# A change to a kernel

A Trainium2 kernel in Tile. Each change is traced through the code before it is run; then its result is given, and at the end why.

## The inputs

From the reference program:

~~~python
kernel_name = 'mk_conv_seq_d4_conv_nhwc256_015a15'
~~~

The reference program's inputs, by name, type and shape:

~~~text
x: float32 [4, 64, 256, 256]
L0_conv_z: float32 [1, 256, 33]
L0_conv_Xw1: float32 [33, 64]
L0_conv_Xb1: float32 [64]
L0_conv_Xw2: float32 [64, 64]
L0_conv_Xb2: float32 [64]
L0_conv_Xw3: float32 [64, 64]
L0_conv_Xb3: float32 [64]
L0_conv_Xwo: float32 [64, 64]
L0_conv_Xfreq: float32 [1, 64]
L0_conv_Yw1: float32 [33, 64]
L0_conv_Yb1: float32 [64]
L0_conv_Yw2: float32 [64, 64]
L0_conv_Yb2: float32 [64]
L0_conv_Yw3: float32 [64, 64]
L0_conv_Yb3: float32 [64]
L0_conv_Ywo: float32 [64, 64]
L0_conv_Yfreq: float32 [1, 64]
L0_conv_bias: float32 [64]
L1_conv_z: float32 [1, 256, 33]
L1_conv_Xw1: float32 [33, 64]
L1_conv_Xb1: float32 [64]
L1_conv_Xw2: float32 [64, 64]
L1_conv_Xb2: float32 [64]
L1_conv_Xw3: float32 [64, 64]
L1_conv_Xb3: float32 [64]
L1_conv_Xwo: float32 [64, 64]
L1_conv_Xfreq: float32 [1, 64]
L1_conv_Yw1: float32 [33, 64]
L1_conv_Yb1: float32 [64]
L1_conv_Yw2: float32 [64, 64]
L1_conv_Yb2: float32 [64]
L1_conv_Yw3: float32 [64, 64]
L1_conv_Yb3: float32 [64]
L1_conv_Ywo: float32 [64, 64]
L1_conv_Yfreq: float32 [1, 64]
L1_conv_bias: float32 [64]
L2_conv_v: float32 [2, 1, 1, 256, 256]
L2_conv_conv_w: float32 [2, 64, 64]
L2_conv_tau: float32 [2, 1, 1, 256, 256]
L3_conv_z: float32 [1, 256, 33]
L3_conv_Xw1: float32 [33, 64]
L3_conv_Xb1: float32 [64]
L3_conv_Xw2: float32 [64, 64]
L3_conv_Xb2: float32 [64]
L3_conv_Xw3: float32 [64, 64]
L3_conv_Xb3: float32 [64]
L3_conv_Xwo: float32 [64, 64]
L3_conv_Xfreq: float32 [1, 64]
L3_conv_Yw1: float32 [33, 64]
L3_conv_Yb1: float32 [64]
L3_conv_Yw2: float32 [64, 64]
L3_conv_Yb2: float32 [64]
L3_conv_Yw3: float32 [64, 64]
L3_conv_Yb3: float32 [64]
L3_conv_Ywo: float32 [64, 64]
L3_conv_Yfreq: float32 [1, 64]
L3_conv_bias: float32 [64]
~~~

## The kernel

This version passes the check below.

~~~python
import math
import numpy as np
import concourse.bass as bass
import concourse.tile as tile
from concourse import mybir
from concourse._compat import with_exitstack
F32 = mybir.dt.float32
F32R = mybir.dt.float32r
AF = mybir.ActivationFunctionType
ALU = mybir.AluOpType
PSUM = bass.MemoryType.PSUM
DRAM = bass.MemoryType.DRAM
B, C, S, EMB, ORD = 4, 64, 256, 33, 64
P = 128
ROW = S + P
GT = 8
BUFS = {"res": 1, "y": 3, "co": 2}
INV_2PI = float(np.float32(1.0 / (2.0 * math.pi)))
MAGIC = float(1.5 * 2.0**23)
C1 = 6.28125
C2 = 2028.0 / 2.0**20
C3 = float(np.float32(2.0 * math.pi - C1 - C2))
PI_IN = float(np.nextafter(np.float32(math.pi), np.float32(0)))
def ap(t, offset, dims):
    return bass.AP(tensor=t.tensor, offset=t.offset + offset, ap=dims)
@with_exitstack
def conv_seq_kernel(ctx, tc, x, fz, fw, bias, decay, haar, haar_row, factors, vt, taut, wmix, out):
    nc = tc.nc
    const = ctx.enter_context(tc.tile_pool(name="const", bufs=1))
    dram = ctx.enter_context(tc.tile_pool(name="dram", bufs=1, space=DRAM))
    hbt = const.tile([P, P], F32, name="hbt")
    hb = const.tile([P, P], F32R, name="hb")
    hrow = const.tile([P, 2, P], F32, name="hrow")
    nc.sync.dma_start(hbt, haar[0])
    nc.sync.dma_start(hrow, haar_row)
    hsinv, ident = hrow[:, 0, :], hrow[:, 1, :]
    wb = const.tile([P, 2, P], F32, name="wb")
    nc.vector.memset(wb, 0.0)
    for r in range(2):
        nc.sync.dma_start(wb[r * C : (r + 1) * C, r, :], wmix)
    bsb = const.tile([P, 3, C], F32, name="bsb")
    nc.sync.dma_start(bsb, ap(bias, 0, [[0, P], [C, 3], [1, C]]))
    scales = dram.tile([S // 4 // GT, P, 2, GT, 16], F32, name="scales")
    pads = [dram.tile([C, 2, ROW], F32, name=f"pad{layer}") for layer in range(3)]
    with tc.tile_pool(name="filt", bufs=2) as fp, tc.tile_pool(name="fps", bufs=4, space=PSUM) as fps:
        signs = fp.tile([P, P], F32, name="signs", bufs=1)
        nc.sync.dma_start(signs, haar[1])
        nc.scalar.copy(hb, signs)
        vts = fp.tile([P, 2, S // 4, 16], F32, name="vts", bufs=1)
        nc.scalar.dma_start(vts[:, 0], vt)
        nc.scalar.dma_start(vts[:, 1], taut)
        fac = fp.tile([P, 2, S // 4, 16], F32, name="fac", bufs=1)
        nc.scalar.dma_start(fac, factors)
        dsb = fp.tile([C, S], F32, name="dsb", bufs=1)
        nc.sync.dma_start(dsb, decay)
        zs, ws = [], []
        for layer in range(3):
            z = fp.tile([EMB, S + 2 * ORD], F32, name=f"z{layer}", tag="z", bufs=3)
            nc.sync.dma_start(z, fz[layer])
            w = fp.tile([ORD, 2, 3 * ORD + 4], F32, name=f"w{layer}", tag="w", bufs=3)
            nc.sync.dma_start(w, fw[layer])
            zs.append(z)
            ws.append(w)
        cur = {}
        both = [(layer, axis) for layer in range(3) for axis in range(2)]
        for step in range(3):
            for layer, axis in both:
                z, w = zs[layer], ws[layer]
                ps = fps.tile([ORD, S], F32, name=f"fp{step}_{layer}_{axis}", tag="fps")
                if step == 0:
                    nc.tensor.matmul(ps, z[:, S + axis * ORD : S + (axis + 1) * ORD], z[:, :S], start=True, stop=True)
                else:
                    nc.tensor.matmul(
                        ps, w[:, axis, (step - 1) * ORD : step * ORD], cur[layer, axis], start=True, stop=True
                    )
                par = 3 * ORD
                u = fp.tile([ORD, S], F32, name=f"u{step}_{layer}_{axis}", tag="u", bufs=3)
                nc.vector.tensor_scalar(
                    u, ps, w[:, axis, par + step : par + step + 1], w[:, axis, par + 3 : par + 4], ALU.add, ALU.mult
                )
                k = fp.tile([ORD, S], F32, name=f"k{step}_{layer}_{axis}", tag="k", bufs=3)
                nc.vector.tensor_scalar(k, u, INV_2PI, MAGIC, ALU.mult, ALU.add)
                nc.vector.tensor_scalar(k, k, -MAGIC, None, ALU.add)
                for c in (C1, C2, C3):
                    nc.vector.scalar_tensor_tensor(u, k, -c, u, ALU.mult, ALU.add)
                nc.vector.tensor_scalar(u, u, PI_IN, -PI_IN, ALU.min, ALU.max)
                h = fp.tile([ORD, S], F32, name=f"h{step}_{layer}_{axis}", tag="h", bufs=12)
                nc.scalar.activation(h, u, AF.Sin)
                cur[layer, axis] = h
        for layer, axis in both:
            w = ws[layer]
            ps = fps.tile([C, S], F32, name=f"fo_{layer}_{axis}", tag="fps")
            nc.tensor.matmul(ps, w[:, axis, 2 * ORD : 3 * ORD], cur[layer, axis], start=True, stop=True)
            f = fp.tile([C, ROW], F32, name=f"f_{layer}_{axis}", tag="f")
            nc.vector.memset(f[:, S:], 0.0)
            nc.vector.scalar_tensor_tensor(
                f[:, :S], ps, 1.0 / (2 * S) if axis == 0 else 1.0, dsb, ALU.mult, ALU.mult
            )
            nc.sync.dma_start(pads[layer][:, axis, :], f)
        for i in range(2):
            nc.vector.tensor_mul(vts[:, i], vts[:, i], fac[:, i])
            nc.sync.dma_start(
                scales[:, :, i].rearrange("n p g j -> p n (g j)"), vts[:, i].rearrange("p (n g) j -> p n (g j)", g=GT)
            )
    zpool = ctx.enter_context(tc.tile_pool(name="zpool", bufs=1))
    tp = ctx.enter_context(tc.tile_pool(name="toep", bufs=5))
    io = ctx.enter_context(tc.tile_pool(name="io", bufs=2))
    mx = ctx.enter_context(tc.tile_pool(name="mx", bufs=2))
    psm = ctx.enter_context(tc.tile_pool(name="psm", bufs=4, space=PSUM))
    psx = ctx.enter_context(tc.tile_pool(name="psx", bufs=2, space=PSUM))
    z = zpool.tile([P, 2, S, C], F32, name="z")
    sd = zpool.tile([P, 8, 2, 2, P], F32, name="sd")
    keep = [dram.tile([C, P, 2, 2, P], F32, name=f"keep{b}") for b in range(B)]
    coef = [dram.tile([2, C, P, S], F32, name=f"coef{b}") for b in range(B)]
    late = dram.tile([C, P, 2, S], F32, name="late")
    def toeplitz(layer, c, name):
        t = tp.tile([P, 2, S], F32, name=name, tag="toep")
        nc.sync.dma_start(t, ap(pads[layer], c * 2 * ROW, [[1, P], [ROW, 2], [1, S]]))
        return t
    def bank(name):
        return psm.tile([P, 2, S], F32, name=name, tag="mm")
    def contract(ps, src, t):
        for m in range(2):
            nc.tensor.matmul(ps[:, m, :], src[:, 0, m * P : (m + 1) * P], t[:, ::-1], start=True, stop=False)
            nc.tensor.matmul(ps[:, m, P:], src[:, 1, m * P : (m + 1) * P], t[:, : P - 1 : -1], start=False, stop=True)
    def first(b, st, key, layer, new):
        def run(c):
            s = st[c]
            ps = bank(f"p{new}_{b}_{c}")
            contract(ps, s[key], s[layer][:, 0, :])
            a = io.tile([P, 2, S], F32, name=f"{new}_{b}_{c}", tag="mid")
            nc.scalar.copy(a, ps)
            s[new] = a
        return run
    def second(b, st, key, layer, res, new, tag, ahead=None):
        def run(c):
            s = st[c]
            if ahead is not None:
                s[ahead] = toeplitz(ahead, c, f"t{ahead}_{b}_{c}")
            ps = bank(f"p{new}_{b}_{c}")
            contract(ps, s[key], s[layer][:, 1, :])
            y = io.tile([P, 2, S], F32, name=f"{new}_{b}_{c}", tag=tag, bufs=BUFS[tag])
            nc.vector.scalar_tensor_tensor(y, s[res], bsb[:, layer, c : c + 1], ps, ALU.mult, ALU.add)
            s[new] = y
        return run
    def butterfly(b):
        d = mx.tile([P, 2, C], F32, name=f"bfly_{b}", tag="mag")
        nc.vector.tensor_sub(d, z[:, :, 0, :], z[:, :, 1, :])
        nc.vector.tensor_add(z[:, :, 0, :], z[:, :, 0, :], z[:, :, 1, :])
        nc.vector.tensor_copy(z[:, :, 1, :], d)
    events = []
    def at(tick, place, run, unit):
        events.append((tick, place, len(events), run, unit))
    def stream(stages, ticks):
        for unit, tick in enumerate(ticks):
            for s, stage in enumerate(stages):
                if stage is not None:
                    at(tick + s, -s, stage, unit)
    def convolutions(b, ticks):
        st = {}
        def load(c):
            xt = io.tile([P, 2, S], F32, name=f"x_{b}_{c}", tag="in", bufs=4)
            nc.sync.dma_start(xt, x[b, c].rearrange("(k p) w -> p k w", p=P))
            st[c] = {"x": xt, 0: toeplitz(0, c, f"t0_{b}_{c}")}
        last_second = second(b, st, "a1", 1, "y0", "y1", "res")
        def pairs(c):
            last_second(c)
            v = st.pop(c)["y1"].rearrange("p k (w e) -> p k w e", e=2)
            t = sd[:, c % 8]
            nc.vector.tensor_add(t[:, :, 0, :], v[:, :, :, 0], v[:, :, :, 1])
            nc.vector.tensor_sub(t[:, :, 1, :], v[:, :, :, 0], v[:, :, :, 1])
            nc.scalar.dma_start(keep[b][c], t)
        def levels(steps):
            def run(n):
                t = sd[:, n % 2 * 4 : n % 2 * 4 + 4]
                for step in steps:
                    v = t[:, :, :, 0, :].rearrange("p c k (w e) -> p (c k) w e", e=2 * step)
                    even, odd = v[:, :, :, 0], v[:, :, :, step]
                    nc.vector.tensor_sub(odd, even, odd)
                    nc.vector.scalar_tensor_tensor(even, even, 2.0, odd, ALU.mult, ALU.subtract)
            return run
        def down(c):
            ps = bank(f"pz_{b}_{c}")
            flat = "p k w -> p (k w)"
            nc.tensor.matmul(
                ps.rearrange(flat), hbt, sd[:, c % 8].rearrange("p k e w -> p (k e w)"), start=True, stop=True
            )
            t = io.tile([P, 2, S], F32, name=f"co_{b}_{c}", tag="co", bufs=BUFS["co"])
            nc.scalar.copy(t, ps)
            nc.sync.dma_start(coef[b][:, c].rearrange("k p w -> p k w"), t)
        stream(
            [load, first(b, st, "x", 0, "a0"), second(b, st, "a0", 0, "x", "y0", "y", ahead=1), first(b, st, "y0", 1, "a1"), pairs],
            ticks,
        )
        for n in range(C // 4):
            end = ticks[4 * n + 3] + 4
            for s, steps in enumerate([(1,), (2, 4), (8, 16, 32, 64)]):
                at(end + 1 + s, 1, levels(steps), n)
            for j in range(4):
                at(end + 4 + j, 2, down, 4 * n + j)
        return ticks[-1] + 11
    def mixing(b, start, n_act):
        st = {}
        def load(g):
            f = mx.tile([P, 2, S], F32, name=f"f_{b}_{g}", tag="f", bufs=3)
            nc.sync.dma_start(f, coef[b].rearrange("k c p w -> (k c) p w")[:, 2 * g : 2 * g + 2])
            st[g] = {"f": f}
            if g % GT == 0:
                t = mx.tile([P, 2, GT, 16], F32, name=f"vt_{b}_{g}", tag="vt")
                nc.sync.dma_start(t, scales[g // GT])
                st["vt", g // GT] = t
        def scale(g, i):
            return st["vt", g // GT][:, i, g % GT, :]
        def over(g, i, n):
            return scale(g, i)[:, :n].unsqueeze(2).to_broadcast([P, n, C])
        def mix(g):
            f = st[g]["f"]
            ps = psx.tile([P, 2, 2, S], F32, name=f"px_{b}_{g}", tag="mix")
            for q in range(2):
                for h in range(2):
                    nc.tensor.matmul(
                        ps[:, h, q, :],
                        f[:, q, h * P : (h + 1) * P],
                        wb.rearrange("p r n -> p (r n)"),
                        start=True,
                        stop=True,
                    )
            if g == 0:
                one, two = ps[:, :, 0, :P], ps[:, :, 0, P:]
                d = mx.tile([P, 2, P], F32, name=f"d_{b}", tag="mag")
                nc.vector.tensor_copy(d, two)
                nc.vector.tensor_sub(two, one, d)
                nc.vector.tensor_add(one, one, d)
            f4 = mx.tile([P, 16, C], F32, name=f"f4_{b}_{g}", tag="f4")
            px = ps.rearrange("p h q (r i o) -> p (h q r i) o", r=2, i=2)
            n = 16 - n_act
            nc.vector.tensor_tensor(f4[:, :n], px[:, :n], over(g, 0, n), ALU.mult)
            for j in range(n, 16):
                nc.scalar.mul(f4[:, j], px[:, j], scale(g, 0)[:, j : j + 1])
            st[g]["f4"] = f4
        def shrink(g):
            f4 = st[g]["f4"]
            mag = mx.tile([P, 16, C], F32, name=f"mag_{b}_{g}", tag="mag")
            nc.scalar.activation(mag, f4, AF.Abs)
            nc.scalar.activation(f4, f4, AF.Sign)
            nc.vector.tensor_sub(mag, mag, over(g, 1, 16))
            st[g]["mag"] = mag
        def signed(g):
            mag = st[g]["mag"]
            nc.vector.scalar_tensor_tensor(mag, mag, 0.0, st[g]["f4"], ALU.max, ALU.mult)
        def add(g):
            parts = st.pop(g)["mag"].rearrange("p (h r i) o -> p h r i o", h=2, i=2)
            nc.vector.tensor_add(z[:, :, 4 * g : 4 * g + 4, :], parts[:, :, :, 0, :], parts[:, :, :, 1, :])
        for g in range(S // 4):
            at(start + g - 2, 0, load, g)
            for s, stage in enumerate([mix, shrink, signed, add]):
                at(start + g + s, -1 - s, stage, g)
    def inverse(b, start, put_off):
        st = {}
        def fetch(c):
            if c == 0:
                butterfly(b)
            r = mx.tile([P, 2, 2, P], F32, name=f"r_{b}_{c}", tag="f", bufs=3)
            nc.sync.dma_start(r, keep[b][c])
            a = mx.tile([P, 2, 2, P], F32, name=f"zc_{b}_{c}", tag="mag")
            nc.scalar.copy(a, z[:, :, :, c].rearrange("p h (i k) -> p h k i", k=2))
            st[c] = {"r": r, "z": a}
        def rows(c):
            a = st[c]["z"]
            ps = psm.tile([P, 2, 2, P], F32, name=f"pw_{b}_{c}", tag="mm")
            for m in range(2):
                nc.tensor.matmul(ps[:, m, 0, :], a[:, 0, m, :], hsinv, start=True, stop=True)
                nc.tensor.transpose(ps[:, m, 1, :], a[:, 1, m, :], ident)
            w = mx.tile([P, 2, 2, 2, P], F32R, name=f"w_{b}_{c}", tag="f4")
            nc.scalar.copy(w[:, 0], ps)
            nc.vector.tensor_tensor(w[:, 1], ps, w[:, 0].bitcast(F32), ALU.subtract)
            st[c]["w"] = w
            if not put_off:
                st[c][2] = toeplitz(2, c, f"t2_{b}_{c}")
        def cols(c):
            ps = psm.tile([P, 2, 2, P], F32, name=f"pu_{b}_{c}", tag="mm")
            flat = "p m e w -> p (m e w)"
            for i in range(2):
                nc.tensor.matmul(
                    ps.rearrange(flat), hb, st[c]["w"][:, i].rearrange(flat), start=(i == 0), stop=(i == 1)
                )
            t = io.tile([P, 2, 2, P], F32, name=f"t_{b}_{c}", tag="res", bufs=BUFS["res"])
            nc.vector.scalar_tensor_tensor(t, st[c]["r"], 0.5, ps, ALU.mult, ALU.add)
            u = io.tile([P, 2, S], F32, name=f"u_{b}_{c}", tag="y", bufs=BUFS["y"])
            v = u.rearrange("p m (w e) -> p m w e", e=2)
            nc.vector.tensor_add(v[:, :, :, 0], t[:, :, 0, :], t[:, :, 1, :])
            nc.vector.tensor_sub(v[:, :, :, 1], t[:, :, 0, :], t[:, :, 1, :])
            st[c]["u"] = u
        stages = [None, fetch, rows, cols]
        if put_off:
            stages.append(lambda c: nc.scalar.dma_start(late[c], st.pop(c)["u"]))
        else:
            stages += last(b, st)
        stream(stages, range(start - 1, start - 1 + C))
    def last(b, st):
        return [
            first(b, st, "u", 2, "a3"),
            second(b, st, "a3", 2, "u", "y3", "co"),
            lambda c: nc.scalar.dma_start(out[b, c].rearrange("(k p) w -> p k w", p=P), st.pop(c)["y3"]),
        ]
    def convolution(b, ticks):
        st = {}
        def load(c):
            u = io.tile([P, 2, S], F32, name=f"v_{b}_{c}", tag="in", bufs=4)
            nc.sync.dma_start(u, late[c])
            st[c] = {"u": u, 2: toeplitz(2, c, f"t2_{b}_{c}")}
        stream([load, *last(b, st)], ticks)
    def spread(begin, end, n=C):
        return [begin + i * (end - begin - 1) // (n - 1) for i in range(n)]
    groups = S // 4
    ready = convolutions(0, range(C))
    ahead = C
    start = ready + 3
    for b in range(B):
        mixing(b, start, 8 if b + 1 < B else 6)
        end = start + groups + 3
        if b + 1 < B:
            ticks = spread(ahead, end + 2)
            if b == B - 2:
                ticks = spread(ahead, end, 44) + spread(end, end + 49, 20)
            ready = convolutions(b + 1, ticks)
        else:
            convolution(b - 1, spread(start - 2, end + 2))
        inverse(b, end, put_off=b == B - 2)
        start = max(end + C, ready + 3)
        ahead = start - 3
    for _, _, _, stage, unit in sorted(events, key=lambda e: e[:3]):
        stage(unit)
def _haar_order():
    down = np.zeros((P, 2), np.int64)
    for q in range(2):
        down[0, q] = q
        n = 1
        while n < P:
            down[n : 2 * n, q] = 2 * n + q * n + np.arange(n)
            n *= 2
    local = np.zeros(P, np.int64)
    n = 1
    while n < P:
        length = P // n
        local[length // 2 :: length] = n + np.arange(n)
        n *= 2
    along = np.concatenate([local, P + np.arange(P)])
    return down.reshape(-1), along, local
def _haar_local():
    h = np.zeros((P, P))
    h[0] = 1.0 / 16.0
    n = 1
    while n < P:
        length = P // n
        for i in range(n):
            h[n + i, i * length : i * length + length // 2] = length**-0.5
            h[n + i, i * length + length // 2 : (i + 1) * length] = -(length**-0.5)
        n *= 2
    return h.astype(np.float32)
def _decay():
    t = np.linspace(0.0, 1.0, S)
    deltas = np.linspace(math.log(0.01) / 1.5, math.log(0.01) / 0.3, C)
    return np.exp(-t[None, :] * np.abs(deltas)[:, None]).astype(np.float32)[:, ::-1].copy()
def kernel(**inputs):
    import concourse.bacc as _bacc
    from concourse.bass_utils import run_bass_kernel_spmd as _run
    g = {k: np.asarray(v) for k, v in inputs.items()}
    def lay(a):
        return np.ascontiguousarray(a)
    layers = ("L0", "L1", "L3")
    fz, fw = [], []
    for n in layers:
        fz.append(np.concatenate([g[f"{n}_conv_z"][0, ::-1].T, g[f"{n}_conv_Xw1"], g[f"{n}_conv_Yw1"]], axis=1))
        axes = []
        for a in "XY":
            axes.append(
                np.concatenate(
                    [g[f"{n}_conv_{a}{w}"] for w in ("w2", "w3", "wo")]
                    + [g[f"{n}_conv_{a}{v}"].reshape(ORD, 1) for v in ("b1", "b2", "b3", "freq")],
                    axis=1,
                )
            )
        fw.append(np.stack(axes, axis=1))
    down, along, level = _haar_order()
    def coefficients(a):
        a = a.reshape(2, S, S)[:, down][:, :, along]
        return lay(a.reshape(2, S // 4, 4, 2, P).transpose(4, 1, 3, 2, 0).reshape(P, S // 4, 16))
    local = _haar_local()
    half = (local * np.where(np.arange(P) == 0, math.sqrt(2.0), 1.0)[:, None]).astype(np.float32)
    scaled = (half * np.float32(math.sqrt(0.5)))[level]
    rows = np.repeat(np.abs(local).max(axis=1), 2).reshape(1, S // 4, 1, 4, 1)
    factors = np.stack(
        [
            (rows * np.stack([first, np.full(P, second)], axis=1).reshape(P, 1, 2, 1, 1) * np.ones((1, 2))).reshape(
                P, S // 4, 16
            )
            for first, second in ((np.abs(scaled).max(axis=1), 0.5), (np.ones(P), math.sqrt(0.5)))
        ],
        axis=1,
    ).astype(np.float32)
    arrays = {
        "x": lay(g["x"]),
        "fz": lay(np.stack(fz)),
        "fw": lay(np.stack(fw)),
        "bias": lay(np.stack([g[f"{n}_conv_bias"] for n in layers])),
        "decay": _decay(),
        "haar": lay(np.stack([local.T, np.sign(local)])),
        "haar_row": lay(np.stack([scaled, np.eye(P, dtype=np.float32)], axis=1)),
        "factors": lay(factors),
        "vt": coefficients(g["L2_conv_v"]),
        "taut": coefficients(g["L2_conv_tau"]),
        "wmix": lay(g["L2_conv_conv_w"].transpose(2, 0, 1).reshape(C, 2 * C)),
    }
    nc = _bacc.Bacc("TRN2", target_bir_lowering=False, num_devices=1)
    args = [
        nc.dram_tensor(f"in_{n}", a.shape, mybir.dt.from_np(a.dtype), kind="ExternalInput").ap()
        for n, a in arrays.items()
    ]
    args.append(nc.dram_tensor("out_y", (B, C, S, S), F32, kind="ExternalOutput").ap())
    with tile.TileContext(nc) as tc:
        conv_seq_kernel(tc, *args)
    r = _run(nc, [{f"in_{n}": a for n, a in arrays.items()}], core_ids=[0])
    return r.results[0]["out_y"]
~~~

## The check

Each version is built for the chip and then run in the instruction-level simulator with its race detector on. The run must end, and the outputs must be finite and agree with the reference within bounds. A version can fail by a data race, a semaphore race, a deadlock, NaN or inf, wrong values, a read of memory that it has not written, or a refusal by the build. The simulator fills memory that was never written with NaN and refuses most reads of bytes that still belong to an earlier tile. Tile gives a tile its slot at its first write; tiles of one tag take their slots in the order in which the code first writes them, while other ready work may be reordered; a deadlock over slots is found when the kernel is built. The race detector takes semaphore waits and drains, with what follows from them, as order. Queue order serves between TensorE's matmuls and transposes, except in the row-tile case below; on another engine it does not order a compute instruction's write after an earlier compute instruction's read, whatever the distance. It also counts as data races, when nothing orders them, two engines on one PSUM bank and 32-partition quadrant, reads included; two matmuls from different row tiles of one tiling mode into one bank and quadrant; and two Pool instructions in which different Q7 cores both read or both write the same 16 partitions, the cores being counted from each operand's start partition. A wait on an engine's compute instruction covers its earlier compute instructions. Most reads of SBUF or PSUM bytes last written under another tensor's name are refused, padding included.

## Change 1, to the kernel above

~~~diff
--- before.py
+++ after.py
@@ -28,94 +28,90 @@
     nc = tc.nc
     const = ctx.enter_context(tc.tile_pool(name="const", bufs=1))
     dram = ctx.enter_context(tc.tile_pool(name="dram", bufs=1, space=DRAM))
-    hbt = const.tile([P, P], F32, name="hbt")
-    hb = const.tile([P, P], F32R, name="hb")
-    hrow = const.tile([P, 2, P], F32, name="hrow")
-    nc.sync.dma_start(hbt, haar[0])
-    nc.sync.dma_start(hrow, haar_row)
-    hsinv, ident = hrow[:, 0, :], hrow[:, 1, :]
-    wb = const.tile([P, 2, P], F32, name="wb")
-    nc.vector.memset(wb, 0.0)
-    for r in range(2):
-        nc.sync.dma_start(wb[r * C : (r + 1) * C, r, :], wmix)
-    bsb = const.tile([P, 3, C], F32, name="bsb")
-    nc.sync.dma_start(bsb, ap(bias, 0, [[0, P], [C, 3], [1, C]]))
-    scales = dram.tile([S // 4 // GT, P, 2, GT, 16], F32, name="scales")
-    pads = [dram.tile([C, 2, ROW], F32, name=f"pad{layer}") for layer in range(3)]
-    with tc.tile_pool(name="filt", bufs=2) as fp, tc.tile_pool(name="fps", bufs=4, space=PSUM) as fps:
-        signs = fp.tile([P, P], F32, name="signs", bufs=1)
-        nc.sync.dma_start(signs, haar[1])
-        nc.scalar.copy(hb, signs)
-        vts = fp.tile([P, 2, S // 4, 16], F32, name="vts", bufs=1)
-        nc.scalar.dma_start(vts[:, 0], vt)
-        nc.scalar.dma_start(vts[:, 1], taut)
-        fac = fp.tile([P, 2, S // 4, 16], F32, name="fac", bufs=1)
-        nc.scalar.dma_start(fac, factors)
-        dsb = fp.tile([C, S], F32, name="dsb", bufs=1)
-        nc.sync.dma_start(dsb, decay)
-        zs, ws = [], []
-        for layer in range(3):
-            z = fp.tile([EMB, S + 2 * ORD], F32, name=f"z{layer}", tag="z", bufs=3)
-            nc.sync.dma_start(z, fz[layer])
-            w = fp.tile([ORD, 2, 3 * ORD + 4], F32, name=f"w{layer}", tag="w", bufs=3)
-            nc.sync.dma_start(w, fw[layer])
-            zs.append(z)
-            ws.append(w)
-        cur = {}
-        both = [(layer, axis) for layer in range(3) for axis in range(2)]
-        for step in range(3):
-            for layer, axis in both:
-                z, w = zs[layer], ws[layer]
-                ps = fps.tile([ORD, S], F32, name=f"fp{step}_{layer}_{axis}", tag="fps")
-                if step == 0:
-                    nc.tensor.matmul(ps, z[:, S + axis * ORD : S + (axis + 1) * ORD], z[:, :S], start=True, stop=True)
-                else:
-                    nc.tensor.matmul(
-                        ps, w[:, axis, (step - 1) * ORD : step * ORD], cur[layer, axis], start=True, stop=True
-                    )
-                par = 3 * ORD
-                u = fp.tile([ORD, S], F32, name=f"u{step}_{layer}_{axis}", tag="u", bufs=3)
-                nc.vector.tensor_scalar(
-                    u, ps, w[:, axis, par + step : par + step + 1], w[:, axis, par + 3 : par + 4], ALU.add, ALU.mult
-                )
-                k = fp.tile([ORD, S], F32, name=f"k{step}_{layer}_{axis}", tag="k", bufs=3)
-                nc.vector.tensor_scalar(k, u, INV_2PI, MAGIC, ALU.mult, ALU.add)
-                nc.vector.tensor_scalar(k, k, -MAGIC, None, ALU.add)
-                for c in (C1, C2, C3):
-                    nc.vector.scalar_tensor_tensor(u, k, -c, u, ALU.mult, ALU.add)
-                nc.vector.tensor_scalar(u, u, PI_IN, -PI_IN, ALU.min, ALU.max)
-                h = fp.tile([ORD, S], F32, name=f"h{step}_{layer}_{axis}", tag="h", bufs=12)
-                nc.scalar.activation(h, u, AF.Sin)
-                cur[layer, axis] = h
-        for layer, axis in both:
-            w = ws[layer]
-            ps = fps.tile([C, S], F32, name=f"fo_{layer}_{axis}", tag="fps")
-            nc.tensor.matmul(ps, w[:, axis, 2 * ORD : 3 * ORD], cur[layer, axis], start=True, stop=True)
-            f = fp.tile([C, ROW], F32, name=f"f_{layer}_{axis}", tag="f")
-            nc.vector.memset(f[:, S:], 0.0)
-            nc.vector.scalar_tensor_tensor(
-                f[:, :S], ps, 1.0 / (2 * S) if axis == 0 else 1.0, dsb, ALU.mult, ALU.mult
-            )
-            nc.sync.dma_start(pads[layer][:, axis, :], f)
-        for i in range(2):
-            nc.vector.tensor_mul(vts[:, i], vts[:, i], fac[:, i])
-            nc.sync.dma_start(
-                scales[:, :, i].rearrange("n p g j -> p n (g j)"), vts[:, i].rearrange("p (n g) j -> p n (g j)", g=GT)
-            )
     zpool = ctx.enter_context(tc.tile_pool(name="zpool", bufs=1))
     tp = ctx.enter_context(tc.tile_pool(name="toep", bufs=5))
     io = ctx.enter_context(tc.tile_pool(name="io", bufs=2))
     mx = ctx.enter_context(tc.tile_pool(name="mx", bufs=2))
     psm = ctx.enter_context(tc.tile_pool(name="psm", bufs=4, space=PSUM))
     psx = ctx.enter_context(tc.tile_pool(name="psx", bufs=2, space=PSUM))
+    hbt = const.tile([P, P], F32, name="hbt")
+    hb = const.tile([P, P], F32R, name="hb")
+    hrow = const.tile([P, 2, P], F32, name="hrow")
+    hsinv, ident = hrow[:, 0, :], hrow[:, 1, :]
+    wb = const.tile([P, 2, P], F32, name="wb")
+    bsb = const.tile([P, 3, C], F32, name="bsb")
     z = zpool.tile([P, 2, S, C], F32, name="z")
     sd = zpool.tile([P, 8, 2, 2, P], F32, name="sd")
     keep = [dram.tile([C, P, 2, 2, P], F32, name=f"keep{b}") for b in range(B)]
     coef = [dram.tile([2, C, P, S], F32, name=f"coef{b}") for b in range(B)]
+    scales = dram.tile([S // 4 // GT, P, 2, GT, 16], F32, name="scales")
+    pads = [dram.tile([2, C, ROW], F32, name=f"pad{layer}") for layer in range(3)]
     late = dram.tile([C, P, 2, S], F32, name="late")
+    room = z.rearrange("p h r c -> p (h r c)")
+    free = [0]
+    def part(n, parts=P):
+        free[0] += n
+        return room[:parts, free[0] - n : free[0]]
+    dsb = part(S + 1)
+    def filters(layer, queue):
+        fz_sb, fw_sb = part(S + P, EMB), part(3 * P + 4)
+        par = 3 * P
+        st = {}
+        def load():
+            nc.sync.dma_start(fz_sb, fz[layer])
+            queue.dma_start(fw_sb, fw[layer])
+        def begin(n):
+            ps = bank(f"fp{layer}_{n}").rearrange("p m s -> p (m s)")[:, :S]
+            if n == 0:
+                nc.tensor.matmul(ps, fz_sb[:, S:], fz_sb[:, :S], start=True, stop=True)
+            else:
+                nc.tensor.matmul(ps, fw_sb[:, (n - 1) * P : n * P], st["h"], start=True, stop=True)
+            u, k = st["u"], st["k"] = part(S), part(S)
+            nc.vector.tensor_scalar(
+                u, ps, fw_sb[:, par + n : par + n + 1], fw_sb[:, par + 3 : par + 4], ALU.add, ALU.mult
+            )
+            nc.vector.tensor_scalar(k, u, INV_2PI, MAGIC, ALU.mult, ALU.add)
+            nc.vector.tensor_scalar(k, k, -MAGIC, None, ALU.add)
+        def finish(n):
+            u, k, h = st["u"], st["k"], part(S)
+            for c in (C1, C2, C3):
+                nc.vector.scalar_tensor_tensor(u, k, -c, u, ALU.mult, ALU.add)
+            nc.vector.tensor_scalar(u, u, PI_IN, -PI_IN, ALU.min, ALU.max)
+            nc.scalar.activation(h, u, AF.Sin)
+            st["h"] = h
+        def end():
+            ps = bank(f"fo{layer}").rearrange("p m s -> p (m s)")[:, :S]
+            nc.tensor.matmul(ps, fw_sb[:, 2 * P : 3 * P], st["h"], start=True, stop=True)
+            f = part(ROW)
+            nc.vector.memset(f[:, S:], 0.0)
+            nc.vector.scalar_tensor_tensor(f[:, :S], ps, dsb[:, S:], dsb[:, :S], ALU.mult, ALU.mult)
+            nc.sync.dma_start(pads[layer].rearrange("a c t -> (a c) t"), f)
+        steps = [(lambda n=n, do=do: do(n)) for n in range(3) for do in (begin, finish)]
+        return [load, *steps, end]
+    def constants():
+        signs = part(P)
+        nc.sync.dma_start(hbt, haar[0])
+        nc.sync.dma_start(signs, haar[1])
+        nc.sync.dma_start(hrow, haar_row)
+        nc.vector.memset(wb, 0.0)
+        for r in range(2):
+            nc.sync.dma_start(wb[r * C : (r + 1) * C, r, :], wmix)
+        nc.scalar.copy(hb, signs)
+    def tables():
+        vts, fac = (part(2 * 16 * S // 4).rearrange("p (i g k) -> p i g k", i=2, k=16) for _ in range(2))
+        def load():
+            nc.sync.dma_start(vts[:, 0], vt)
+            nc.sync.dma_start(vts[:, 1], taut)
+            nc.sync.dma_start(fac, factors)
+        def scale(i):
+            nc.vector.tensor_mul(vts[:, i], vts[:, i], fac[:, i])
+            nc.sync.dma_start(
+                scales[:, :, i].rearrange("n p g j -> p n (g j)"), vts[:, i].rearrange("p (n g) j -> p n (g j)", g=GT)
+            )
+        return [load, lambda: scale(0), lambda: scale(1)]
     def toeplitz(layer, c, name):
         t = tp.tile([P, 2, S], F32, name=name, tag="toep")
-        nc.sync.dma_start(t, ap(pads[layer], c * 2 * ROW, [[1, P], [ROW, 2], [1, S]]))
+        nc.sync.dma_start(t, ap(pads[layer], c * ROW, [[1, P], [C * ROW, 2], [1, S]]))
         return t
     def bank(name):
         return psm.tile([P, 2, S], F32, name=name, tag="mm")
@@ -312,6 +308,16 @@
         stream([load, *last(b, st)], ticks)
     def spread(begin, end, n=C):
         return [begin + i * (end - begin - 1) // (n - 1) for i in range(n)]
+    one, two, three = filters(0, nc.scalar), filters(1, nc.scalar), filters(2, nc.sync)
+    one[0]()
+    nc.sync.dma_start(dsb, decay)
+    two[0]()
+    nc.sync.dma_start(bsb, ap(bias, 0, [[0, P], [C, 3], [1, C]]))
+    for do in (one[1], one[2], two[1], one[3], one[4], two[2], one[5], one[6], two[3], one[7], *two[4:]):
+        do()
+    for tick, do in enumerate([constants, None, None, *three, *tables()], 4):
+        if do is not None:
+            at(tick, 3, lambda unit, do=do: do(), 0)
     groups = S // 4
     ready = convolutions(0, range(C))
     ahead = C
@@ -361,7 +367,9 @@
 def _decay():
     t = np.linspace(0.0, 1.0, S)
     deltas = np.linspace(math.log(0.01) / 1.5, math.log(0.01) / 0.3, C)
-    return np.exp(-t[None, :] * np.abs(deltas)[:, None]).astype(np.float32)[:, ::-1].copy()
+    d = np.exp(-t[None, :] * np.abs(deltas)[:, None]).astype(np.float32)[:, ::-1]
+    scale = np.repeat(np.array([1.0 / (2 * S), 1.0], np.float32), C)
+    return np.concatenate([np.tile(d, (2, 1)), scale[:, None]], axis=1)
 def kernel(**inputs):
     import concourse.bacc as _bacc
     from concourse.bass_utils import run_bass_kernel_spmd as _run
@@ -372,16 +380,13 @@
     fz, fw = [], []
     for n in layers:
         fz.append(np.concatenate([g[f"{n}_conv_z"][0, ::-1].T, g[f"{n}_conv_Xw1"], g[f"{n}_conv_Yw1"]], axis=1))
-        axes = []
-        for a in "XY":
-            axes.append(
-                np.concatenate(
-                    [g[f"{n}_conv_{a}{w}"] for w in ("w2", "w3", "wo")]
-                    + [g[f"{n}_conv_{a}{v}"].reshape(ORD, 1) for v in ("b1", "b2", "b3", "freq")],
-                    axis=1,
-                )
-            )
-        fw.append(np.stack(axes, axis=1))
+        w = np.zeros((2, ORD, 3 * P + 4), np.float32)
+        for i, a in enumerate("XY"):
+            for k, name in enumerate(("w2", "w3", "wo")):
+                w[i, :, k * P + i * ORD : k * P + (i + 1) * ORD] = g[f"{n}_conv_{a}{name}"]
+            for k, name in enumerate(("b1", "b2", "b3", "freq")):
+                w[i, :, 3 * P + k] = g[f"{n}_conv_{a}{name}"].reshape(ORD)
+        fw.append(w.reshape(P, 3 * P + 4))
     down, along, level = _haar_order()
     def coefficients(a):
         a = a.reshape(2, S, S)[:, down][:, :, along]
~~~

### Trace

1. Hunks, in order.
 - The `filt` and `fps` pools and all their tiles go. The const tiles `hbt`, `hb`, `hrow`, `wb`, `bsb` are now created after all pools open, and their writes move.
 - `pads` changes from `[C, 2, ROW]` to `[2, C, ROW]`. `scales` only moves.
 - `room` is a flat view of `z`, and `part(n)` hands out consecutive columns of it.
 - `filters` runs both axes at once on 128 partitions, with PSUM from tag `mm`. `constants` and `tables` are deferred functions.
 - The `toeplitz` offsets are `c * ROW` and `[C * ROW, 2]`.
 - Filters 0 and 1 are emitted before the stream. `constants`, filter 2 and the tables become events from tick 4, place 3.
 - On the host, `_decay` gives [128, 257], and `fw` becomes block-diagonal [128, 388] per layer.

2. Does the scratch fit in `z`, and do its parts overlap?
 - `z` has 2*256*64 = 32768 columns.
 - `dsb` takes 257. Each filter takes 384 + 388, then three times (256+256+256), then 384, so 3460 each and 10380 for three.
 - `signs` takes 128 and `vts` with `fac` take 2 * 2048 = 4096. The sum is 14861, below 32768.
 - `free[0]` only grows, so no column is handed out twice. The mixed order of calls changes only the positions.

3. SBUF and PSUM totals.
 - z is 131072 and sd 16384.
 - const is 512+512+1024+1024+768 = 3840, and toep is 5*2048 = 10240.
 - io is (4+2+1+3+2)*2048 = 24576.
 - mx is f 6144, mag 8192, f4 8192 and vt 2048, so 24576.
 - The sum is 210688 bytes. The Trainium skill's SBUF page leaves about 208 KiB, so about 2,100 bytes remain. No main-phase tile grew, and the removed pool only reduces demand.
 - In PSUM, `psm` has 4 one-bank slots and `psx` 2 slots of 4096 bytes, which is 4 banks. That makes exactly eight.

4. Are Python names bound before use? `filters` uses `bank`, and its first call stands after `def bank`. `at` and `events` exist before the new loop. `u, k = st["u"], st["k"] = part(S), part(S)` assigns the same pair to both targets. The lambdas bind `n=n, do=do`, and `stage(unit)` reaches `lambda unit, do=do: do()`. The locals `one, two` in `mix` are its own. This closes.

5. Order of the filter stages.
 - The list from `filters` is load, begin0, finish0, begin1, finish1, begin2, finish2, end, with indices 0 to 7.
 - Filter 0 runs 1,2,3,4,5,6,7. Filter 1 runs 1,2,3, then `two[4:]` = 4,5,6,7.
 - Each has its own `st`, and every `begin(n>0)` follows the finish that set `st["h"]`.
 - Filter 2 has ticks 7 to 14 in order.

6. Shapes at step 0: lhsT `fz_sb[:, S:]` is [33,128] and rhs is [33,256], so the output is [128,256] in the first 1024 bytes of a one-bank tile. The stationary columns are Xw1 then Yw1, so X lies on partitions 0–63 and Y on 64–127. All DVE operands start at partition 0, and only `ps` is in PSUM.

7. Later steps.
 - Host line `w[i, :, k * P + i * ORD : k * P + (i + 1) * ORD]` puts X in rows 0–63, columns 0–63, and Y in the other diagonal block; `w.reshape(P, ...)` stacks i outermost.
 - The rest is zero, so `fw_sb[:, (n-1)*P : n*P]` adds only 0 times a finite sine.
 - w2 is block 0 (n=1), w3 block 1 (n=2), wo block 2 (`2 * P : 3 * P`). Biases sit at 384+n and freq at 387, matching `par + n` and `par + 3`.
 - `fw_sb` has 3*128+4 = 388 columns, as the host array does.

8. The decay product: `dsb[:, S:]` is a [128,1] fp32 column, 1/512 for partitions 0–63 and 1.0 for 64–127. Before, axis 0 had `1.0 / (2 * S)`. `np.tile(d, (2, 1))` repeats the channel rows. The ordering (ps*scale)*decay is unchanged. A pointer scalar in SBUF is legal here.

9. Could the pad layout mismatch?
 - `f` partition a*64+c goes to row `(a c)`. `toeplitz` for c reads c*384 and c*384 + 64*384, which are axis 0 and axis 1.
 - The largest offset, c=63, axis 1, is 63*384 + 24576 + 127 + 255 = 49150, below 49152.
 - Columns 256–383 come from `memset(f[:, S:], 0.0)`. Every byte is written.

10. First reads against deferred writes.
 - Layer 0 pads are read at tick 0, after `one[7]`. Layer 1 pads are read at tick 2, after `two[7]`. `bsb` is loaded before any event.
 - `hbt` is written at tick 4. The first `down` is at `end + 4` with end = 3+4 = 7, tick 11.
 - `ready` is 63+11 = 74 and start 77. `scales` is first read at tick 75 and written at ticks 16 and 17, after the load at 15. `wb` is read at 77.
 - Layer 2 pads are written at tick 14 and read only in `inverse`, whose `fetch` begins at end = 144. `hb`, `hsinv` and `ident` also wait until then.
 - `dsb` is loaded before `one[7]` uses it. No read precedes its write.

11. Is `z` read where only scratch stands? `mixing` g=0..63 writes `z[:, :, 4*g : 4*g+4, :]`, covering 256 rows in both halves before `butterfly` in `fetch(0)`. The final add for g=63 is at start+63+3 = end-1. Scratch and data share the one tensor `z`, so the name rule is met. `fz_sb` leaves partitions 33–127 unwritten, but no scratch operand reads them.

12. Can an add overwrite scratch still in use? The last scratch readers are the `scales` DMAs out of `vts`, the filter 2 pad DMA and the `hb` copy. The writer is `nc.vector.tensor_add` on `z`, through another access pattern of the same tile. Tile records write-after-read over overlapping accesses and emits the waits, DMA included. The mix before that add also needs `vt`, loaded from `scales`, whose DMAs read `vts`. The other readers rest on Tile's tracking of `z`.

13. Could the shared `mm` tag deadlock? Each filter bank has one matmul and one DVE reader, then frees. At tick 8, place 3, filter 2's begin matmul needs only loaded inputs; at tick 10 it needs `h` from tick 9. None needs a later `mm` tile, so four slots in emission order always drain.

14. PSUM hazards: each matmul is a full-array `start=True, stop=True`; DVE then reads through Tile's wait, in a bank no other tile holds.

15. Tables: `part(2048)` rearranged with i=2, k=16 gives g=64, matching `vt` [P,64,16] and `factors` [P,2,64,16]. `vts[:, i]` splits as 8 by 8. The SBUF partition stays in dim 0.

16. Weighing: no fault was found. The riskiest new access is the scratch inside `z`, later overwritten by `add`. It closes through `free[0] += n` for disjointness and Tile's dependencies on the one tile `z`. The version is expected to pass; residual risk lies in the tracking across the flattened view.

Verdict before the run: it passes the check (chance of passing: 88 in 100).

### Result

The version passed the check.

## Why change 1 passed

A near version read memory that it had not written, or went out of bounds:

~~~text
RuntimeError: Attempt to read data for sbuf tensor bsb_82 (id: 10) accessed memory that's uninitialized
~~~

From that version to this one:

~~~diff
--- before.py
+++ after.py
@@ -91,5 +91,4 @@
     def constants():
         signs = part(P)
-        nc.sync.dma_start(bsb, ap(bias, 0, [[0, P], [C, 3], [1, C]]))
         nc.sync.dma_start(hbt, haar[0])
         nc.sync.dma_start(signs, haar[1])
@@ -314,4 +313,5 @@
     nc.sync.dma_start(dsb, decay)
     two[0]()
+    nc.sync.dma_start(bsb, ap(bias, 0, [[0, P], [C, 3], [1, C]]))
     for do in (one[1], one[2], two[1], one[3], one[4], two[2], one[5], one[6], two[3], one[7], *two[4:]):
         do()
~~~

The place most easily broken is the gap between the events and the constants moved out of the opening block. `second` reads `bsb[:, layer, c : c + 1]` at tick c + 2, so unit 0 reads it at tick 2. `constants` is an event at tick 4, place 3.

In the near version, `nc.sync.dma_start(bsb, ...)` stood inside `constants`. The reads for c = 0 at tick 2 and c = 1 at tick 3 were emitted before it. So was c = 2 at tick 4, because its place is -2 and sorts before 3. The message names `bsb_82` as uninitialized, and these two edits are the only difference. Which instruction stopped the run is not printed; likely it was the c = 0 read. A read emitted before any write has no producer to depend on, so no wait protects it.

This version issues the load after `two[0]()` and before any event runs, so Tile can make every read wait for it. The other contents of `constants` are needed later: `hbt` at tick 11, `wb` at 77, and `hb` and `hrow` after `fetch` at 144.

The deciding rule is the message's refusal of unwritten bytes, together with the emission order in the code.

The trace in hindsight. The forecast was right. Step 10 decided it: "`bsb` is loaded before any event". It did not give the first `bsb` read, which is tick 2, two ticks before `constants`.

Step 14 is false in "each matmul is a full-array": a filter's first matmul contracts 33 partitions, as step 6 says with lhsT [33,128]. Nothing turned on it. Step 10 is false in that layer 2 pads are "read only in `inverse`": `load` in `convolution` also calls `toeplitz(2, c, ...)`, for the batch whose last convolution is put off. That read comes much later than tick 144, so the order still holds.

The recounts hold: 14861 of 32768 scratch columns, 210688 bytes with about 2,100 left, largest pad offset 49150, and ticks 75, 77, 143 and 144. The pass settles, for the simulator, the doubt in steps 12 and 16 about tracking scratch through the flattened view of `z`. A run on a chip was not run.

To carry over. When setup loads are moved into a tick-sorted event list, compute for each loaded tile the tick and place of its first reader and check that the load is emitted earlier; a constant used by the first pipeline stages cannot share a later event with the rest.
